# A change to a kernel

A Trainium2 kernel in raw Bass. Each change is traced through the code before it is run; then its result is given, and at the end why.

## The inputs

From the reference program:

~~~python
kernel_name = 'mk_gnn_ffn_d1_gnn_r8_cf3b71'
~~~

The reference program's inputs, by name, type and shape:

~~~text
x: float32 [12500, 256]
src: int32 [212500]
dst: int32 [212500]
L0_gnn_W1: float32 [256, 256]
L0_gnn_b1: float32 [256]
L0_gnn_W2: float32 [256, 256]
L0_gnn_b2: float32 [256]
L0_gnn_gamma1: float32 [256]
L0_gnn_beta1: float32 [256]
L0_gnn_gamma2: float32 [256]
L0_gnn_beta2: float32 [256]
L0_ffn_router_w1: float32 [256, 128]
L0_ffn_router_b1: float32 [128]
L0_ffn_router_w2: float32 [128, 6]
L0_ffn_router_b2: float32 [6]
L0_ffn_expert_w1: float32 [6, 256, 256]
L0_ffn_expert_b1: float32 [6, 256]
L0_ffn_expert_w2: float32 [6, 256, 256]
L0_ffn_expert_b2: float32 [6, 256]
L0_ffn_expert_w3: float32 [6, 256, 256]
L0_ffn_expert_b3: float32 [6, 256]
~~~

## The kernel

This version passes the check below. Parts that the changes do not touch are left out, as marked.

~~~python
from contextlib import ExitStack
import numpy as np
import concourse.bass as bass
from concourse import mybir
F32 = mybir.dt.float32
BF16 = mybir.dt.bfloat16
I32 = mybir.dt.int32
U32 = mybir.dt.uint32
ALU = mybir.AluOpType
ACT = mybir.ActivationFunctionType
AX = mybir.AxisListType
RMAX = bass.bass_isa.ReduceOp.max
RADD = bass.bass_isa.ReduceOp.add
P = 128
RB = 112
BPC = 4
CH = RB * BPC
EC = P
CPG = 4
GE = EC * CPG
WIN = 64
GWIN = 256
DCH = 16
TB = 4
TOK = P * TB
SLOTS = 8
BIG = float(1 << 20)
EPS = 1e-5
def sizes(n_nodes, n_edges):
    n_chunks = -(-n_nodes // CH)
    n_chunks += -n_chunks % 4
    n_groups = -(-n_edges // GE)
    stride = -(-n_groups // (4 * n_chunks)) * 4
    n_groups += -n_groups % (2 * stride)
    n_tables = -(-(n_groups + 4) // P)
    return n_chunks, n_groups, n_tables, stride
def wait(eng, sem, value):
    if not isinstance(value, int) or value > 0:
        eng.wait_ge(sem, value)
def hold(eng):
    eng.nop(nofuse=True)
class Chain:
    def __init__(self, eng, sem):
        self.eng, self.sem, self.base, self.n = eng, sem, 0, 0
    def begin(self, base):
        self.base, self.n = base, 0
    def step(self, instruction):
        self.n += 1
        instruction.then_inc(self.sem, 1)
        self.eng.wait_ge(self.sem, self.base + self.n)
def gnn_moe(nc, N, E, x, src, dst, W1, b1, W2, b2, gamma1, beta1, gamma2, beta2,
            rw1, rb1, rw2, rb2, ew1, eb1, ew2, eb2, ew3, eb3, out):
    D = x.shape[1]
    KH = D // P
# ... lines 55 to 57 left out
    NPAD = NCH * CH
# ... lines 59 to 62 left out
    TG = min(NT * P, NG + 32)
    TAIL = N - (NCH - 1) * CH
    PAIRS = NCH // 2
    PARTS = 3
# ... lines 67 to 81 left out
    t_dram = [nc.dram_tensor(f"messages_{n}", (NPAD, PARTS * D), BF16, kind="Internal").ap() for n in (1, 2)]
# ... lines 83 to 85 left out
    with ExitStack() as ctx:
        def sb(name, shape, dt=F32):
            return ctx.enter_context(nc.sbuf_tensor(name, shape, dt))
        def sem(name):
            return ctx.enter_context(nc.semaphore(name))
# ... lines 91 to 97 left out
        ring = sb("ring", [P, SLOTS * PARTS * D // 2])
# ... lines 99 to 106 left out
        idx_stage = sb("idx_stage", [P, 2, SLOTS], I32)
# ... lines 108 to 124 left out
        ps = ctx.enter_context(nc.psum_tensor("ps", [P, 8, 512], F32))
# ... lines 126 to 140 left out
        dstT_i, digit_i = lend(4 * TG * CPG).bitcast(I32), lend(4 * TG * CPG).bitcast(I32)
# ... lines 142 to 151 left out
        rel3 = relT.rearrange("p (g j) -> p g j", j=CPG)
        src3 = srcT.bitcast(I32).rearrange("p (g j) -> p g j", j=CPG)
        srcidx = srcT.bitcast(I32)
        dg = ring[0:NHI // 2, 0:P]
        counted_in = ring[:, P:P + 2 * NHI].rearrange("p (j h) -> p j h", j=2)
        ring_bf = ring[:, :].bitcast(BF16)
        slots = ring_bf.rearrange("p (s f) -> p s f", s=SLOTS)
# ... lines 159 to 161 left out
        y_parts = [mem[0:RB, n * PART:(n + 1) * PART].bitcast(BF16).rearrange("p (b f) -> p b f", b=BPC)
                   for mem in (ring, rows_mem) for n in range(2)]
# ... lines 164 to 204 left out
        old_ring, old_tables = Region(ring), Region(tables)
# ... lines 206 to 216 left out
        tile_rows = [old_acc.take(P, TB, ROW) for _ in range(2)]
        xT, h1T, h2T = [old_acc.take(P, KH, TOK) for _ in range(3)]
        yrow = [old_acc.take(P, TB, D) for _ in range(2)]
        fill = old_acc.take(P, TB, ROW)
        out_idx, wsel, wsel2 = old_acc.take(P, 2, TB).bitcast(I32), old_acc.take(P, 2, TB), old_acc.take(P, 2, TB)
# ... lines 222 to 232 left out
        edges_in, consts_in, w_row, dn_in, router_in = sem("edges_in"), sem("consts_in"), sem("w_row"), sem("dn_in"), sem("router_in")
# ... lines 234 to 239 left out
        deg_onehot, deg_summed, dinv_ready = sem("deg_onehot"), sem("deg_summed"), sem("dinv_ready")
# ... lines 241 to 247 left out
        got = sems("got", SLOTS)
# ... lines 249 to 275 left out
        y_biased, y_weighted, ids_ready, added = sem("y_biased"), sem("y_weighted"), sem("ids_ready"), sems("added", 2)
# ... lines 277 to 280 left out
        def nodes(ap, t):
            return ap[bass.ds(t * CH, CH), :].rearrange("(b p) f -> p b f", p=RB)
        def in_pairs(eng, body, last=PAIRS):
# ... lines 284 to 289 left out
        def turned_rows(q):
            return ps[0:RB, 2 * q:2 * q + 2, :].rearrange("p a (b f) -> p (a b) f", b=2)
# ... lines 292 to 320 left out
        deg_sums = ps[:, NT, 0:2 * (NHI + HWIN)].rearrange("p (j h) -> p j h", j=2)
        def last_banks(t):
            return 4 if t < STRIDES - 1 or (t - STRIDES) % 2 == 0 else 6
        def half(t, u):
            return (t - u) // 2 if isinstance(t, int) else t // 2
# ... lines 326 to 346 left out
        def _(sp):
# ... lines 348 to 363 left out
            def late_load(n):
                sp.dma_start(x_late[:, bass.ds(n * BPC, BPC), :], nodes(x, EARLY + n)).then_inc(late_in, 16)
# ... lines 366 to 375 left out
            sp.wait_ge(dinv_ready, 1)
            sp.dma_start(dinv_dram.rearrange("(h l) -> h l", l=P), dg[:, :]).then_inc(dn_in, 16)
            sp.wait_ge(dn_in, 16)
            sp.dma_start(dn[:, :], dinv_dram.rearrange("(n p) -> n p", p=RB)).then_inc(dn_in, 16)
# ... lines 380 to 384 left out
            def v_store(t, q):
                sp.wait_ge(lo_done[0], t + 1)
                sp.dma_start(nodes(t_dram[0], t), v_parts[q]).then_inc(stored[q], 16)
# ... lines 388 to 399 left out
            def dinv_load(t):
                wait(sp, chunks_used, t * DINV_STEP)
                sp.dma_start(dinvT[:, bass.ds(t * CH, CH)], dinv_row[:, bass.ds(t * CH, CH)].to_broadcast([P, CH])).then_inc(dinv_in, 16)
# ... lines 403 to 405 left out
            def y_store(t, q):
                sp.wait_ge(lo_done[1], t + 1)
                sp.dma_start(nodes(t_dram[1], t), y_parts[q]).then_inc(stored[q], 16)
# ... lines 409 to 445 left out
            sp.dma_start(routed[NX * XR:NX * XR + TOK, :].rearrange(whole, b=TB), fill_flat).then_inc(filled, 16)
            for tail in tails:
                sp.dma_start(routed[bass.ds(tail, TOK), :].rearrange(whole, b=TB), fill_flat).then_inc(filled, 16)
            sp.wait_ge(filled, 16 * (NX + 2))
            for q in range(XBUFS):
                sp.wait_ge(routed_out[q], 16 * 2 * B2 * len(range(q, PAIRS, XBUFS)))
            def tile_load(s, u):
                wait(sp, tile_turned, s - 1)
                wait(sp, ids_ready, s - 1)
                hold(sp)
                at = sp.value_load(tile_at_int[0:1, bass.ds(s, 1)], min_val=0, max_val=NX * XR)
                sp.dma_start(tile_rows[u].rearrange("p b f -> p (b f)"),
                             routed[bass.ds(at, TOK), :].rearrange(whole, b=TB)).then_inc(rows_in[u], 16)
            in_pairs(sp, tile_load, TILES // 2)
            for u in range(2):
                sp.wait_ge(added[u], 16 * TB * TILES // 2)
        @block.gpsimd
        def _(pool):
            pool.memset(ident[:, :], 0.0).then_inc(ident_ready, 1)
            pool.iota(iota_i, pattern=[[1, GWIN]], base=0, channel_multiplier=0).then_inc(iota_ready, 1)
            pool.iota(group_i, pattern=[[P, NT]], base=0, channel_multiplier=1).then_inc(group_ready, 1)
            pool.wait_ge(ident_ready, 1)
            pool.affine_select(out=ident[:, :], in_=ident[:, :], compare_op=ALU.not_equal, fill=1.0, base=0,
                               pattern=[[-1, P]], channel_multiplier=1).then_inc(ident_ready, 1)
            pool.memset(zeros_bf, 0.0).then_inc(ident_ready, 1)
            pool.wait_ge(span_ready, 1)
            pool.partition_all_reduce(flags[:, 1:2], flags[:, 0:1], P, RMAX).then_inc(span_all, 1)
            pool.wait_ge(deg_total, 1)
            pool.partition_all_reduce(deg_check[:, 1:2], deg_check[:, 0:1], P, RADD).then_inc(deg_checked, 1)
            def gathers(layer):
                done = layer * GATHERS
                for q in range(4):
                    pool.wait_ge(stored[q], 16 * (NCH // 4) * (layer + 1))
                def gather(i, u, first):
                    c0 = i * (2 * SLOTS) + u * SLOTS
                    pool.wait_ge(stage_ready, i * 2 + u + 1 + done // SLOTS)
                    for s in range(SLOTS):
                        wait(pool, chunks_used, c0 + s - SLOTS + 1 + done)
                        hold(pool)
                        pool.indirect_dma_start(
                            out=slots[:, s, :], out_offset=None, in_=t_dram[layer],
                            in_offset=bass.IndirectOffsetOnAxis(ap=idx_stage[:, u, s:s + 1], axis=0),
                        ).then_inc(got[s], 16)
                for u in range(2):
                    gather(0, u, True)
                if GATHERS > 2 * SLOTS:
                    with pool.Fori(1, GATHERS // (2 * SLOTS)) as i:
                        for u in range(2):
                            gather(i, u, False)
            gathers(L1)
            def keep_y(t, u):
                pool.wait_ge(y_ready, t + 1)
                hold(pool)
                pool.tensor_copy(acc[:, :, bass.ds(t * CH, CH)], ybuf[u]).then_inc(y_kept, 1)
            in_pairs(pool, keep_y)
            gathers(L2)
            pool.wait_ge(agg_done, 2)
            pool.iota(iota_pb, pattern=[[RB, B2]], base=0, channel_multiplier=1).then_inc(masks_made, 1)
            pool.memset(tri_f, 1.0).then_inc(masks_made, 1)
            pool.wait_ge(masks_made, 2)
            pool.affine_select(out=tri_f, in_=tri_f, compare_op=ALU.is_gt, fill=0.0, base=0, pattern=[[1, RB]],
                               channel_multiplier=-1).then_inc(masks_made, 1)
            def route(i, q):
                pool.wait_ge(rows_ready, i + 1)
                hold(pool)
                for c in range(2):
                    for b in range(B2):
                        pool.indirect_dma_start(
                            out=routed, out_offset=bass.IndirectOffsetOnAxis(ap=addr_int[:, q, c, b:b + 1], axis=0),
                            in_=xrow[q][:, b, :], in_offset=None).then_inc(routed_out[q], 16)
            with pool.Fori(0, PAIRS // XBUFS) as j:
                for q in range(XBUFS):
                    route(j * XBUFS + q, q)
            for i in range(PAIRS - PAIRS % XBUFS, PAIRS):
                route(i, i % XBUFS)
            for u in range(2):
                pool.wait_ge(x1_out[u], 16 * PAIRS)
            def add_rows(s, u):
                pool.wait_ge(y_weighted, s + 1)
                wait(pool, added[1 - u], 16 * TB * (half(s - 1, 1 - u) + 1) if not isinstance(s, int) or s > 0 else 0)
                hold(pool)
                for b in range(TB):
                    pool.indirect_dma_start(
                        out=out, out_offset=bass.IndirectOffsetOnAxis(ap=out_idx[:, u, b:b + 1], axis=0),
                        in_=yrow[u][:, b, :], in_offset=None, compute_op=ALU.add).then_inc(added[u], 16)
                    pool.wait_ge(added[u], 16 * TB * half(s, u) + 16 * b + 16)
                    hold(pool)
            in_pairs(pool, add_rows, TILES // 2)
        @block.scalar
        def _(act):
            act.wait_ge(dst_turned, 1)
            for n in range(NT):
                ng = min(P, TG - n * P)
                turned = ps[:, NT + n, :].rearrange("p (j g) -> p g j", j=CPG)
                last = act.activation(src3[:, n * P:n * P + ng, :], turned[:, 0:ng, :], ACT.Copy)
            last.then_inc(src_kept, 1)
            unused = rbuf[0:RB, 0, :, :]
            row_steps = Chain(act, row_chain)
            def row_stats(t, u):
                row_steps.begin(t * 3)
                act.wait_ge(stat_x_in[u], 16 * (half(t, u) + 1))
                wait(act, stats_done, t)
                hold(act)
                for b in range(BPC):
                    last = act.activation(unused[:, b, :], xbuf[0:RB, u, b, :], ACT.Identity, accum_out=ln_part[:, 0, b:b + 1])
                row_steps.step(last)
                hold(act)
                act.activation(ln_mean[:, bass.ds(t * BPC, BPC)], ln_part[:, 0, :], ACT.Copy, scale=1.0 / D)
                row_steps.step(act.activation(ln_part[:, 1, :], ln_part[:, 0, :], ACT.Copy, scale=-1.0 / D))
                hold(act)
                for b in range(BPC):
                    last = act.activation(unused[:, b, :], xbuf[0:RB, u, b, :], ACT.Square, bias=ln_part[:, 1, b:b + 1],
                                          accum_out=ln_part[:, 2, b:b + 1])
                row_steps.step(last)
                hold(act)
                act.activation(ln_tmp[:, 0, bass.ds(t * BPC, BPC)], ln_part[:, 2, :], ACT.Copy, scale=1.0 / D).then_inc(stats_done, 1)
            in_pairs(act, row_stats, EARLY // 2)
            act.wait_ge(root_wanted, 1)
            act.activation(dg, dg, ACT.Sqrt).then_inc(root_done, 1)
            act.wait_ge(root_wanted, 2)
            act.activation(ln_rstd[:, :], ln_tmp[:, 0, :], ACT.Sqrt).then_inc(root_done, 1)
            def v_high(t, q):
                act.wait_ge(v_ready, t + 1)
                wait(act, stored[q], 16 * (t // 4))
                hold(act)
                act.activation(v_parts[q][:, :, 0:D], v_row[q], ACT.Copy).then_inc(hi_done[0], 1)
            def v_middle(t, q):
                act.wait_ge(r1_done[0], t + 1)
                hold(act)
                act.activation(v_parts[q][:, :, D:2 * D], v_left[q], ACT.Copy).then_inc(mid_done[0], 1)
            def v_keep(t, q):
                act.wait_ge(v_turned, t + 1)
                hold(act)
                act.activation(acc[:, :, bass.ds(t * CH, CH)], ps[:, 2 * q:2 * q + KH, 0:CH], ACT.Copy).then_inc(v_kept, 1)
            def v_step(t, q):
                ends = isinstance(t, int)
                if not ends or t > 0:
                    v_middle(t - 1, (q - 1) % 4)
                if not ends or t + 1 < NCH:
                    v_high(t + 1, (q + 1) % 4)
                v_keep(t, q)
            v_high(0, 0)
            in_fours(act, v_step)
            v_middle(NCH - 1, 3)
            def aggregate(layer):
                done = layer * GATHERS
                def stage(i, u):
                    wait(act, chunks_used, (i - 1) * (2 * SLOTS) + u * SLOTS + SLOTS + done)
                    hold(act)
                    act.activation(idx_stage[:, u, :], srcidx[:, bass.ds(i * (2 * SLOTS) + u * SLOTS, SLOTS)],
                                   ACT.Copy).then_inc(stage_ready, 1)
                def stages(i):
                    for u in range(2):
                        stage(i, u)
                def add_bias(t):
                    act.wait_ge(lin_scaled[layer], t + 1)
                    hold(act)
                    for k in range(KH):
                        last = act.activation(acc[:, k, bass.ds(t * CH, CH)], lin_tmp[:, k, :], ACT.Identity,
                                              bias=vec[:, 3 * layer, k:k + 1])
                    last.then_inc(lin_biased[layer], 1)
                def stride_end(g):
                    if not isinstance(g, int) or g >= 3:
                        add_bias(g - 3)
                with act.If(bad == 0):
                    strides(act, stages, stride_end)
                    for t in range(max(STRIDES - 3, 0), NCH):
                        add_bias(t)
                with act.Else():
                    stages(0)
                    with act.Fori(1, NG // 4) as i:
                        stages(i)
                    with act.Fori(0, NCH) as t:
                        add_bias(t)
                act.wait_ge(bn_var, layer + 1)
                act.activation(bn_sc[:, 0, :], bn_sc[:, 1, :], ACT.Sqrt).then_inc(bn_sd, 1)
            act.wait_ge(src_kept, 1)
            act.wait_ge(consts_in, 16 * NCONST)
            act.wait_ge(flag_ready, 1)
            bad = act.value_load(bad_int[0:1, 0:1], min_val=0, max_val=1)
            aggregate(L1)
            act.wait_ge(bn_ready, 1)
            def relu(t):
                for k in range(KH):
                    part = acc[:, k, bass.ds(t * CH, CH)]
                    last = act.activation(part, part, ACT.Relu, bias=bn_sc[:, 3, k:k + 1], scale=bn_sc[:, 2, k:k + 1])
                last.then_inc(relu_done, 1)
            def y_step(t, q):
                ends = isinstance(t, int)
                if not ends or t > 0:
                    act.wait_ge(r1_done[1], t)
                    hold(act)
                    act.activation(y_parts[(q - 1) % 4][:, :, D:2 * D], turned_rows((q - 1) % 4), ACT.Copy).then_inc(mid_done[1], 1)
# ... lines 639 to 641 left out
                act.activation(y_parts[q][:, :, 0:D], turned_rows(q), ACT.Copy).then_inc(hi_done[1], 1)
# ... lines 643 to 648 left out
            act.activation(y_parts[3][:, :, D:2 * D], turned_rows(3), ACT.Copy).then_inc(mid_done[1], 1)
# ... lines 650 to 653 left out
            def norm_x(t, u, par):
# ... lines 655 to 657 left out
                for b in range(BPC):
                    at = t * BPC + b
                    last = act.activation(xhat[u][:, b, :], x_in[par][u][:, b, :], ACT.Identity,
                                          bias=ln_bias[:, bass.ds(at, 1)], scale=ln_rstd[:, bass.ds(at, 1)])
# ... lines 662 to 671 left out
            def batch_norm2(t, u):
                wait(act, z_turned, t - 1)
                hold(act)
                for k in range(KH):
                    last = act.activation(zb[u][:, k, :], acc[:, k, bass.ds(t * CH, CH)], ACT.Identity,
                                          bias=bn_sc[:, 3, k:k + 1], scale=bn_sc[:, 2, k:k + 1])
                last.then_inc(zb_done, 1)
            def keep_xfT(t):
# ... lines 680 to 682 left out
                act.activation(xfT, ps[:, 4:4 + KH, 0:CH], ACT.Copy).then_inc(xfT_done, 1)
            def router_hidden(t):
# ... lines 685 to 687 left out
                act.activation(rhT, ps[:, 6, 0:CH], ACT.Relu, bias=rb1_sb[:, 0:1]).then_inc(rhT_done, 1)
# ... lines 689 to 722 left out
            def take_expert(s, u, part):
# ... lines 724 to 731 left out
                e = act.value_load(tile_e_int[0:1, bass.ds(s, 1)], min_val=0, max_val=NX - 1)
                c0, c1 = ((0, EA), (EA, EA + EB))[part]
                hold(act)
                act.activation(we[u][:, c0:c1].unsqueeze(1), wx[:, bass.ds(e, 1), c0:c1], ACT.Copy).then_inc(done, 1)
            def keep_xT(s):
                wait(act, l1_done, 2 * s)
                act.wait_ge(tile_turned, s + 1)
                hold(act)
                act.activation(xT, ps[:, 0:KH, :], ACT.Copy).then_inc(xT_done, 1)
            def hidden(layer, s, u):
                done, used, hT, bank, out_sem = ((l1_done, (l2_done, 2 * s), h1T, 2, h1_act),
                                                 (l2_done, (l3_done, s), h2T, 4, h2_act))[layer]
                wait(act, *used)
                act.wait_ge(done, 2 * s + 1)
                hold(act)
                bias = we[u][:, 2 * KH * D + layer * KH:2 * KH * D + layer * KH + 1]
                act.activation(hT[:, 0, :], ps[:, bank, :], ACT.Relu, bias=bias).then_inc(out_sem, 1)
            def tile(s, u, next1, next2):
                hidden(1, s, u)
                if next2:
                    take_expert(s + 2, u, 0)
                if next1:
                    hidden(0, s + 1, 1 - u)
                    take_expert(s + 1, 1 - u, 1)
                if next2:
                    keep_xT(s + 2)
            take_expert(0, 0, 0)
            take_expert(1, 1, 0)
            take_expert(0, 0, 1)
            keep_xT(0)
            hidden(0, 0, 0)
            keep_xT(1)
            tiles(act, tile)
        @block.vector
        def _(dve):
            chain = Chain(dve, dve_chain)
            step = chain.step
            dve.wait_ge(iota_ready, 1)
            dve.tensor_copy(iota_bf[:, :], iota_i).then_inc(iota_bf_ready, 1)
            dve.wait_ge(edges_in, 32)
            dve.tensor_copy(src_f, src_i)
            step(dve.tensor_copy(dst_f, dst_i))
            dve.memset(marker[:, 0, 3:4], 0.0).then_inc(edges_ready, 1)
            step(dve.tensor_scalar(tmp_f, dst_f, 0.0, BIG, ALU.is_lt, ALU.mult))
            step(dve.tensor_tensor(tmp_f, tmp_f, dst_f, ALU.add))
            step(dve.tensor_reduce(wlo[:, :], tmp_f, AX.X, ALU.min))
            step(dve.tensor_reduce(whi[:, :], dst_f, AX.X, ALU.max))
            step(dve.tensor_scalar(wlo[:, :], wlo[:, :], float(WMAX), None, ALU.min))
            step(dve.tensor_tensor(whi[:, :], whi[:, :], wlo[:, :], ALU.subtract))
            dve.wait_ge(group_ready, 1)
            step(dve.tensor_copy(group_f, group_i))
            step(dve.tensor_scalar(group_lo, group_f, CH / STRIDE, -float(CH), ALU.mult, ALU.add))
            step(dve.tensor_scalar(group_lo, group_lo, float(WMAX), None, ALU.min))
            step(dve.tensor_tensor(group_lo, wlo[:, :], group_lo, ALU.is_lt))
            step(dve.scalar_tensor_tensor(out=whi[:, :], in0=group_lo, scalar=BIG, in1=whi[:, :], op0=ALU.mult, op1=ALU.add))
            dve.tensor_reduce(flags[:, 0:1], whi[:, :], AX.X, ALU.max).then_inc(span_ready, 1)
            dve.wait_ge(span_all, 1)
            step(dve.tensor_scalar(flags[:, 2:3], flags[:, 1:2], float(WIN), None, ALU.is_lt))
            step(dve.tensor_scalar(flags[:, 3:4], flags[:, 2:3], -1.0, 1.0, ALU.mult, ALU.add))
            dve.tensor_copy(bad_int[:, :], flags[:, 3:4]).then_inc(flag_ready, 1)
            step(dve.tensor_scalar(wlo[:, :], wlo[:, :], flags[:, 2:3], None, ALU.mult))
            dve.tensor_copy(w_int[:, :], wlo[:, :]).then_inc(w_ready, 1)
            def keep_table(table):
                for n in range(NT):
                    ng = min(P, TG - n * P)
                    turned = ps[:, n, :].rearrange("p (j g) -> p g j", j=CPG)
                    last = dve.tensor_copy(table[:, n * P:n * P + ng, :], turned[:, 0:ng, :])
                return last
            dve.wait_ge(dst_turned, 1)
            for n in range(NT):
                last = dve.tensor_scalar(dst_f[:, n, :], dst_f[:, n, :], wlo[:, n:n + 1], None, ALU.subtract)
            last.then_inc(rel_ready, 1)
            keep_table(dstT_i.rearrange("p (g j) -> p g j", j=CPG)).then_inc(dst_kept, 1)
            dve.wait_ge(dst_kept, 1)
            step(dve.tensor_scalar(digit_i, dstT_i, LOW - 1, None, ALU.bitwise_and))
            step(dve.tensor_copy(loT, digit_i))
            step(dve.tensor_scalar(digit_i, dstT_i, LOW.bit_length() - 1, None, ALU.arith_shift_right))
            dve.tensor_copy(hiT, digit_i)
            dve.wait_ge(iota_bf_ready, 1)
            dve.wait_ge(ident_ready, 2)
            dve.tensor_reduce(parity, ident[:, :].rearrange("p (l j) -> p j l", j=2), AX.X, ALU.add)
            step(dve.tensor_copy(iota_rep, iota_bf[:, 0:max(NHI, LOW)].unsqueeze(2).to_broadcast([P, max(NHI, LOW), DCH])))
            dve.wait_ge(tables_turned, 1)
            keep_table(rel3).then_inc(tables_ready, 1)
            dve.wait_ge(w_row, 48)
            first_w = w_all[:, 0:NG].rearrange("p (b g) -> p b g", g=BASE_GROUPS)[:, :, 0]
            step(dve.tensor_scalar(base_i, first_w, LOW.bit_length() - 1, None, ALU.arith_shift_right))
            step(dve.tensor_copy(base_f, base_i))
            by_base = "p (b c) -> p b c"
            dve.tensor_tensor(hrT[:, 0:NG * CPG].rearrange(by_base, b=NBASE), hiT[:, 0:NG * CPG].rearrange(by_base, b=NBASE),
                              base_f.unsqueeze(2).to_broadcast([P, NBASE, DBASE * DCH]), ALU.subtract).then_inc(base_ready, 1)
            dve.wait_ge(base_ready, 1)
            def deg_step(d, u, high, oh, before):
                wait(dve, deg_summed, before)
                width = oh.shape[1]
                here = bass.ds(d * DCH, DCH)
                pairs = [P, DCH // 2, LOW, 2]
                dve.tensor_tensor(oh_lo[u], iota_rep[:, 0:LOW, 0:2].unsqueeze(1).to_broadcast(pairs),
                                  loT[:, here].rearrange("p (a j) -> p a j", j=2).unsqueeze(2).to_broadcast(pairs), ALU.is_equal)
                dve.tensor_tensor(oh, iota_rep[:, 0:width, :],
                                  high[:, here].unsqueeze(1).to_broadcast([P, width, DCH]), ALU.is_equal).then_inc(deg_onehot, 1)
            def fast_steps(b):
                for u in range(DBASE):
# ... lines 835 to 865 left out
            dve.tensor_scalar(dg, ps[0:NHI // 2, NT + 1, 0:P], 1.0, None, ALU.add).then_inc(root_wanted, 1)
            dve.wait_ge(root_done, 1)
            dve.reciprocal(dg, dg).then_inc(dinv_ready, 1)
# ... lines 869 to 881 left out
            def aggregate(run):
                def sums(at, width):
                    return acc[:, :, bass.ds(at, width)]
                def partial(u, width):
                    return ps[:, 2 * u:2 * u + KH, 0:width]
                def product_done(n):
                    wait(dve, chunks_used, n * CPG + run * GATHERS if not isinstance(n, int) or n > 0 else 0)
                def make_onehot(g, u):
                    for j in range(CPG):
                        last = dve.tensor_scalar(onehot[:, u, j, 0:WIN], iota_bf[:, 0:WIN],
                                                 relT[:, bass.ds(g * CPG + j, 1)], None, ALU.is_equal)
                    last.then_inc(oh_fast[run], 1)
                def fast(g, u):
# ... lines 895 to 897 left out
                    w = dve.value_load(wrow[0:1, bass.ds(g, 1)], min_val=0, max_val=WMAX)
# ... lines 899 to 901 left out
                def general(g):
                    dve.wait_ge(rk_gen[run], g * (NW + 1) + 1)
                    hold(dve)
                    dve.tensor_copy(relk[:, :], relT[:, bass.ds(g * CPG, CPG)]).then_inc(rk_gen[run], 1)
# ... lines 906 to 921 left out
                def scale(t, bank=4):
# ... lines 923 to 926 left out
                    part = dinvT[:, bass.ds(t * CH, CH)].unsqueeze(1).to_broadcast([P, KH, CH])
                    dve.tensor_tensor(lin_tmp, ps[:, bank:bank + KH, 0:CH], part, ALU.mult).then_inc(lin_scaled[run], 1)
                def stats(t, width=CH):
                    dve.wait_ge(lin_biased[run], t + 1)
                    hold(dve)
                    for k in range(KH):
                        last = dve.bn_stats(bnst[:, k, bass.ds(t, 1), :].rearrange("p o s -> p (o s)"),
                                            acc[:, k, bass.ds(t * CH, width)])
# ... lines 935 to 938 left out
                def stride_end(g):
                    if not isinstance(g, int) or g >= 2:
                        scale(g - 2)
                    if not isinstance(g, int) or g >= 3:
                        stats(g - 3)
                with dve.If(bad == 0):
                    make_onehot(0, 0)
                    strides(dve, fours, stride_end)
                    dve.wait_ge(ev_fast[run], NG)
                    dve.memset(marker[:, run, 3:4], 0.0).then_inc(agg_done, 1)
                    for t in range(max(STRIDES - 2, 0), NCH):
                        if t > 0:
                            stats(t - 1)
                        scale(t, last_banks(t))
                with dve.Else():
                    dve.memset(marker[:, run, 0:1], 0.0).then_inc(mm_gen[run], 1)
                    dve.memset(marker[:, run, 1:2], 0.0).then_inc(ev_gen[run], 1)
                    dve.memset(marker[:, run, 4:5], 0.0).then_inc(rk_gen[run], 1)
                    with dve.Fori(0, NG) as g:
                        general(g)
                    dve.wait_ge(ev_gen[run], NG * NW + 1)
                    dve.memset(marker[:, run, 3:4], 0.0).then_inc(agg_done, 1)
                    scale(0)
                    with dve.Fori(1, NCH) as t:
                        stats(t - 1)
                        scale(t)
                step(stats(NCH - 1, TAIL))
                for k in range(KH):
                    last = dve.bn_aggr(bn_mv[:, k, :], bnst[:, k, :, :].rearrange("p t s -> p (t s)"))
                step(last)
                dve.tensor_scalar(bn_sc[:, 1, :], bn_mv[:, :, 1], EPS, None, ALU.add).then_inc(bn_var, 1)
                dve.wait_ge(bn_sd, run + 1)
                step(dve.reciprocal(bn_sc[:, 1, :], bn_sc[:, 0, :]))
                step(dve.tensor_tensor(bn_sc[:, 2, :], vec[:, 3 * run + 1, :], bn_sc[:, 1, :], ALU.mult))
                step(dve.tensor_tensor(bn_sc[:, 3, :], bn_mv[:, :, 0], bn_sc[:, 2, :], ALU.mult))
                dve.tensor_tensor(bn_sc[:, 3, :], vec[:, 3 * run + 2, :], bn_sc[:, 3, :], ALU.subtract).then_inc(bn_ready, 1)
            dve.wait_ge(dn_turned, 1)
            step(dve.tensor_copy(dcol[:, :], ps[0:RB, 7, 0:NBLK]))
            step(dve.tensor_tensor(dcol[:, :], dcol[:, :], ln_rstd[:, :], ALU.mult))
            def v_rows(t, q):
                dve.wait_ge(x_in_sem[q], 16 * (t // 4 + 1))
                hold(dve)
                for b in range(BPC):
                    at = t * BPC + b
                    last = dve.tensor_scalar(v_row[q][:, b, :], v_row[q][:, b, :], ln_mean[:, bass.ds(at, 1)],
                                             dcol[:, bass.ds(at, 1)], ALU.subtract, ALU.mult)
                last.then_inc(v_ready, 1)
            def v_rest(t, q):
                dve.wait_ge(hi_done[0], t + 1)
                wait(dve, lo_done[0], t - 3)
                dve.tensor_tensor(v_left[q], v_row[q], v_parts[q][:, :, 0:D], ALU.subtract).then_inc(r1_done[0], 1)
            def v_low(t, q):
                dve.wait_ge(mid_done[0], t + 1)
                dve.tensor_tensor(v_parts[q][:, :, 2 * D:3 * D], v_left[q], v_parts[q][:, :, D:2 * D],
                                  ALU.subtract).then_inc(lo_done[0], 1)
            def v_step(t, q):
                ends = isinstance(t, int)
                if not ends or t + 1 < NCH:
                    v_rows(t + 1, (q + 1) % 4)
                v_rest(t, q)
                if not ends or t > 0:
                    v_low(t - 1, (q - 1) % 4)
            v_rows(0, 0)
            in_fours(dve, v_step)
            v_low(NCH - 1, 3)
            dve.wait_ge(consts_in, 16 * NCONST)
            dve.wait_ge(v_kept, NCH)
            aggregate(L1)
            def y_cols(t, u):
                dve.wait_ge(relu_done, t + 1)
                wait(dve, y_turned, t - 1)
                wait(dve, y_kept, t - 1)
                dve.tensor_tensor(ybuf[u], acc[:, :, bass.ds(t * CH, CH)],
                                  dinvT[:, bass.ds(t * CH, CH)].unsqueeze(1).to_broadcast([P, KH, CH]), ALU.mult).then_inc(y_ready, 1)
# ... lines 1013 to 1043 left out
            def x1_rows(t, u, par):
# ... lines 1045 to 1047 left out
                rows = ps[0:RB, 2 * u:2 * u + 2, :].rearrange("p a (b f) -> p (a b) f", b=2)
# ... lines 1049 to 1051 left out
                wait(dve, x1_out[u], 16 * half(t, u))
# ... lines 1053 to 1088 left out
            def route1(i):
                route_steps.begin(i * ROUTE_STEPS - (PLACE_STEPS if not isinstance(i, int) or i > 0 and late(i - 1) else 0))
                dve.wait_ge(lg_mm, i * 2 + 2)
                logits = ps[0:RB, 7, 0:B2 * 8].rearrange("p (b n) -> p b n", b=B2)[:, :, 0:NX]
# ... lines 1093 to 1120 left out
            def places(i):
                dve.wait_ge(ranked, i + 1)
                ranks = ps[0:RB, 7, RANKS:RANKS + B2 * NX].rearrange("p (b e) -> p b e", e=NX)
# ... lines 1124 to 1159 left out
            step(dve.tensor_scalar(fill[:, :, D:D + 1], iota_pb[:, 0:1].unsqueeze(1).to_broadcast([P, TB, 1]),
# ... lines 1161 to 1163 left out
            dve.tensor_copy(count, ps[0:1, 7, 0:NX])
# ... lines 1165 to 1185 left out
            def hidden(layer, s, u):
                done, used, hT, bank, out_sem = ((l1_done, (l2_done, 2 * s), h1T, 3, h1_dve),
                                                 (l2_done, (l3_done, s), h2T, 5, h2_dve))[layer]
                wait(dve, *used)
                dve.wait_ge(done, 2 * s + 2)
                bias = we[u][:, 2 * KH * D + layer * KH + 1:2 * KH * D + layer * KH + 2]
                dve.tensor_scalar(hT[:, 1, :], ps[:, bank, :], bias, 0.0, ALU.add, ALU.max).then_inc(out_sem, 1)
            def keep_ids(s, u):
                dve.wait_ge(rows_in[u], 16 * (half(s, u) + 1))
                dve.wait_ge(expert_a, s + 1)
                wait(dve, added[u], 16 * TB * half(s, u))
# ... lines 1197 to 1201 left out
                dve.scalar_tensor_tensor(out=wsel2[:, u, :], in0=columns[3], scalar=number, in1=columns[2],
                                         op0=ALU.not_equal, op1=ALU.mult)
                dve.tensor_copy(out_idx[:, u, :], columns[0]).then_inc(ids_ready, 1)
            def y_rows(s, u):
                dve.wait_ge(ids_ready, s + 1)
                dve.tensor_tensor(wsel[:, u, :], wsel[:, u, :], wsel2[:, u, :], ALU.add)
                dve.wait_ge(l3_done, s + 1)
                wait(dve, added[u], 16 * TB * half(s, u))
                dve.wait_ge(expert_b, s + 1)
                rows = ps[:, 6:8, :].rearrange("p a (b f) -> p (a b) f", b=2)
                bias = we[u][:, EA + KH * D:EA + EB].unsqueeze(1).to_broadcast([P, TB, D])
                hold(dve)
                dve.tensor_tensor(yrow[u], rows, bias, ALU.add).then_inc(y_biased, 1)
                dve.wait_ge(y_biased, s + 1)
                hold(dve)
                for b in range(TB):
                    last = dve.tensor_scalar(yrow[u][:, b, :], yrow[u][:, b, :], wsel[:, u, b:b + 1], None, ALU.mult)
                last.then_inc(y_weighted, 1)
            def tile(s, u, next1, next2):
                hidden(1, s, u)
                if next1:
                    hidden(0, s + 1, 1 - u)
                y_rows(s, u)
                if next1:
                    keep_ids(s + 1, 1 - u)
            keep_ids(0, 0)
            hidden(0, 0, 0)
            tiles(dve, tile)
        @block.tensor
        def _(pe):
            def turn(out, in_, last_sem=None):
                n = in_.shape[0]
                return pe.transpose(out, in_, ident[0:n, 0:n])
            def turn_table(table, bank):
                for n in range(NT):
                    for j in range(CPG):
                        last = turn(ps[:, bank + n, j * P:(j + 1) * P], table[:, n, j * P:(j + 1) * P])
                return last
            pe.wait_ge(ident_ready, 2)
            pe.wait_ge(edges_ready, 1)
            turn_table(dst_f, 0)
            turn_table(src_f, NT).then_inc(dst_turned, 1)
            pe.wait_ge(rel_ready, 1)
            pe.wait_ge(dst_kept, 1)
            turn_table(dst_f, 0).then_inc(tables_turned, 1)
            pe.wait_ge(src_kept, 1)
            pe.wait_ge(ident_ready, 3)
            pe.wait_ge(base_ready, 1)
            def deg_zeros(start):
                return pe.matmul(ps[:, NT, 0:2 * (NHI + HWIN)], zeros_bf, zeros_bf[:, 0:1].to_broadcast([P, 2 * (NHI + HWIN)]),
                                 start=start, stop=not start)
            def pair_product(u, j, oh, at, start, stop):
                return pe.matmul(deg_sums[:, :, at], oh_lo[u][:, j, :, :].rearrange("p w j -> p (w j)"),
                                 oh[:, :, 2 * j:2 * j + 2].rearrange("p w j -> p j w"), start=start, stop=stop)
            deg_zeros(True)
            with pe.Fori(0, NBASE) as b:
                base = pe.value_load(base_i[0:1, bass.ds(b, 1)], min_val=0, max_val=NHI - 1)
                for k in range(DBASE):
                    pe.wait_ge(deg_onehot, b * DBASE + k + 1)
                    hold(pe)
                    for j in range(DCH // 2):
                        last = pair_product(k, j, oh_win[k], bass.ds(base, HWIN), False, False)
                    last.then_inc(deg_summed, 1)
                hold(pe)
            deg_zeros(False).then_inc(deg_summed, 1)
            pe.wait_ge(deg_flag, 1)
            uncounted = pe.value_load(deg_bad[0:1, 0:1], min_val=0, max_val=1)
            def deg_product(d, u, first=False, final=False):
                pe.wait_ge(deg_onehot, DSTEPS + d + 1)
                hold(pe)
                for j in range(DCH // 2):
                    last = pair_product(u, j, oh_hi[u], slice(0, NHI), first and j == 0, final and j == DCH // 2 - 1)
                last.then_inc(deg_summed, 1)
# ... lines 1275 to 1284 left out
            for c in range(2):
                for j in range(2):
                    last = pe.matmul(ps[0:NHI // 2, NT + 1, c * LOW:(c + 1) * LOW],
# ... lines 1288 to 1293 left out
            def aggregate(run):
                done = run * GATHERS
                def product(u, ohu, j, s, width):
                    for k in range(KH):
                        for n in range(PARTS):
                            last = pe.matmul(ps[:, 2 * u + k, 0:width], slots[:, s, n * D + k * P:n * D + (k + 1) * P],
# ... lines 1300 to 1302 left out
                def landed(s, use):
                    pe.wait_ge(got[s], 16 * (use + done // SLOTS + 1))
                def fast(i, q):
# ... lines 1306 to 1308 left out
                    for j in range(CPG):
                        s = (q * CPG + j) % SLOTS
                        landed(s, i * 2 + (q * CPG + j) // SLOTS)
# ... lines 1312 to 1324 left out
                def lin_part(t, m, bank=4):
                    for k in range(KH):
                        last = pe.matmul(ps[:, bank + m, 0:CH], wconv[:, run, k, m * P:(m + 1) * P],
                                         acc[:, k, bass.ds(t * CH, CH)], start=k == 0, stop=k == KH - 1)
# ... lines 1329 to 1364 left out
            pe.wait_ge(dn_in, 32)
            turn(ps[0:RB, 7, 0:NBLK], dn[:, :]).then_inc(dn_turned, 1)
            def v_turn(t, q):
                pe.wait_ge(v_ready, t + 1)
                wait(pe, v_kept, t - 3)
                for b in range(BPC):
                    for k in range(KH):
                        last = turn(ps[:, 2 * q + k, b * RB:(b + 1) * RB], v_row[q][:, b, k * P:(k + 1) * P])
# ... lines 1373 to 1377 left out
            def y_turn(t, q):
                pe.wait_ge(y_ready, t + 1)
                wait(pe, lo_done[1], t - 3)
                for b in range(BPC):
                    for k in range(KH):
                        at = (b % 2) * D + k * P
                        last = turn(ps[0:RB, 2 * q + b // 2, at:at + P], ybuf[q % 2][:, k, b * RB:(b + 1) * RB])
# ... lines 1385 to 1390 left out
            def turn_z(t, u):
# ... lines 1392 to 1394 left out
                for b in range(BPC):
                    for k in range(KH):
                        at = (b % 2) * D + k * P
                        last = turn(ps[0:RB, 2 * u + b // 2, at:at + P], zb[u][:, k, b * RB:(b + 1) * RB])
                last.then_inc(z_turned, 1)
            def router(t, u, q):
# ... lines 1401 to 1403 left out
                for b in range(BPC):
                    for k in range(KH):
                        last = turn(ps[:, 4 + k, b * RB:(b + 1) * RB], xrow[q][:, u * BPC + b, k * P:(k + 1) * P])
                last.then_inc(x_turned, 1)
            def router_mm(t):
# ... lines 1409 to 1411 left out
                for k in range(KH):
                    last = pe.matmul(ps[:, 6, 0:CH], rw1_sb[:, k, :], xfT[:, k, :], start=k == 0, stop=k == KH - 1)
                last.then_inc(rh_done, 1)
            def router_logits(t, u):
# ... lines 1416 to 1418 left out
                for b in range(BPC):
                    at = (u * BPC + b) * 8
                    last = pe.matmul(ps[0:RB, 7, at:at + NX], rhT[:, b * RB:(b + 1) * RB], rw2_sb, start=True, stop=True)
                last.then_inc(lg_mm, 1)
            def rank(i):
# ... lines 1424 to 1428 left out
                pe.matmul(ps[0:RB, 7, RANKS:RANKS + B2 * NX], tri_bf, every, start=True, stop=False)
                pe.matmul(ps[0:RB, 7, RANKS:RANKS + B2 * NX], ones_bf[:, 0:RB], run_bf.unsqueeze(1).to_broadcast([RB, B2, NX]),
                          start=False, stop=False)
                for b in range(B2 - 1):
                    n = B2 - 1 - b
                    last = pe.matmul(ps[0:RB, 7, RANKS + (b + 1) * NX:RANKS + B2 * NX], ones_bf[:, 0:RB],
# ... lines 1435 to 1457 left out
            pe.matmul(ps[:, 7, 0:NX], ones_bf, run_bf, start=True, stop=True).then_inc(counted, 1)
            pe.wait_ge(tiles_known, 1)
            def turn_tile(s, u):
                pe.wait_ge(rows_in[u], 16 * (half(s, u) + 1))
                wait(pe, xT_done, s)
                hold(pe)
                for b in range(TB):
                    for k in range(KH):
                        last = turn(ps[:, k, b * P:(b + 1) * P], tile_rows[u][:, b, k * P:(k + 1) * P])
                last.then_inc(tile_turned, 1)
            def hidden(layer, s, u):
                if layer == 0:
                    pe.wait_ge(xT_done, s + 1)
                    pe.wait_ge(expert_a, s + 1)
                    rhs, done, free, bank = xT, l1_done, (h1_act, h1_dve), 2
                else:
                    pe.wait_ge(h1_act, s + 1)
                    pe.wait_ge(h1_dve, s + 1)
                    rhs, done, free, bank = h1T, l2_done, (h2_act, h2_dve), 4
# ... lines 1477 to 1479 left out
                for m in range(KH):
                    for k in range(KH):
                        last = pe.matmul(ps[:, bank + m, :], w_of(u, layer, k, m * P, (m + 1) * P), rhs[:, k, :],
                                         start=k == 0, stop=k == KH - 1)
                    last.then_inc(done, 1)
            def rows_out(s, u):
# ... lines 1486 to 1490 left out
                for b in range(TB):
                    for k in range(KH):
                        last = pe.matmul(ps[:, 6 + b // 2, (b % 2) * D:(b % 2 + 1) * D], h2T[:, k, b * P:(b + 1) * P],
# ... lines 1494 to 1529 left out
    args.append(nc.dram_tensor("out_0_dram", shape, _mybir.dt.float32, kind="ExternalOutput").ap())
# ... lines 1531 to 1533 left out
~~~

## The check

Each version is built for the chip and then run in the instruction-level simulator with its race detector on. The run must end, and the outputs must be finite and agree with the reference within bounds. A version can fail by a data race, a semaphore race, a deadlock, NaN or inf, wrong values, a read of memory that it has not written, or a refusal by the build. The simulator fills memory that was never written with NaN and refuses most reads of bytes that still belong to an earlier tile.

## Change 1, to the kernel above

~~~diff
--- before.py
+++ after.py
@@ -528,8 +528,6 @@
                     pool.indirect_dma_start(
                         out=out, out_offset=bass.IndirectOffsetOnAxis(ap=out_idx[:, u, b:b + 1], axis=0),
                         in_=yrow[u][:, b, :], in_offset=None, compute_op=ALU.add).then_inc(added[u], 16)
-                    pool.wait_ge(added[u], 16 * TB * half(s, u) + 16 * b + 16)
-                    hold(pool)
             in_pairs(pool, add_rows, TILES // 2)
         @block.scalar
         def _(act):
~~~

### Trace

1. The diff has one hunk, in the gpsimd block, `add_rows`. Two lines leave the `for b in range(TB)` loop: `pool.wait_ge(added[u], 16 * TB * half(s, u) + 16 * b + 16)` and its `hold(pool)`. Touched: semaphores `added[0]` and `added[1]`, the DRAM tensor `out`, and the source buffers `yrow[u]` and `out_idx[:, u, :]`. Shapes and indices stay.

2. Counts before and after. TB is 4, so each tile adds 4 × 16 = 64 to `added[u]`. For s=0, u=0 the removed waits were 16, 32, 48, 64. Now four accumulating DMAs are issued back to back. For s=1, u=1, the remaining wait is `added[0] >= 64*(half(0,0)+1)` = 64. For s=2, u=0 it is `added[1] >= 64*(half(1,1)+1)` = 64. A middle trip, s=6, needs `added[1] >= 64*(half(5,1)+1)` = 192, which is all of tiles 1, 3 and 5.

3. Can a wait on `added` now be met by the wrong increments? Four DMAs share one semaphore in flight, and an intermediate value would not say which landed. The surviving waits ask only for multiples of 64. Tile s+2 cannot issue until `added[1-u]` shows all of tile s+1, and tile s+1 was issued only after all of tile s. So at each threshold no DMA beyond it has been issued. The last trip is covered by the sync engine's `sp.wait_ge(added[u], 16 * TB * TILES // 2)`, again a full total. No semaphore race follows.

4. Do the vector writers overwrite the sources early? `y_rows` has `wait(dve, added[u], 16 * TB * half(s, u))` before `yrow[u]` is written. `keep_ids` has the same wait before `out_idx[:, u, :]`. For s=2 both ask for 64, the whole of tile 0. The sources hold still during all four DMAs.

5. Is the removed `hold(pool)` needed elsewhere? The next `add_rows` has its own waits and `hold(pool)` ahead of its DMAs. Nothing in the loop needs the removed nop for a register. Deadlock is not introduced either, since only waits leave and every increment remains.

6. What orders the four accumulates on `out` among themselves? Each carries `compute_op=ALU.add` and a target of `out` by `out_idx[:, u, b:b+1]`. The Trainium skill's page "DMA: Bandwidth & Descriptors" says that an accumulate reads its destination and writes it later with nothing holding the bytes, even on one ring, and that the completion semaphore must be waited for. The common gpsimd queue therefore closes nothing. What remains is whether the four index columns ever name the same row.

7. Real rows: a tile is taken for one expert by `tile_e_int`, and a token should appear once in one expert's list. The printed lines do not show a collision between real rows. The two experts of one token fall into different tiles, which the cross-tile wait of step 2 orders.

8. Padding rows: `fill[:, :, D:D + 1]` is built from `iota_pb[:, 0:1].unsqueeze(1).to_broadcast([P, TB, 1])`. The iota with `channel_multiplier=1` puts p in column 0. The scalar operands are left out, but the broadcast makes the result equal for b = 0, 1, 2, 3 on each partition. `fill_flat` goes to `routed[NX * XR:NX * XR + TOK]` and to each expert tail. `tile_load` may take `at` up to NX*XR, so a wholly unused tile loads this block. `keep_ids` copies `columns[0]` to `out_idx`; its definition is left out, and column D is the index column on the evident reading.

9. By hand for such a tile: partition 5 names one row r in all four columns. DMA b=0 reads and adds into r; b=1 does the same with no wait between, and so do b=2 and b=3. A partly filled tile repeats the tail rows. The DMA takes no bounds argument, so these rows are accesses to `out`, not dropped ones.

10. Could zero weights hide it? The padding contributes zero, so a simulator that applies each DMA whole would still give right numbers. The race concerns unordered accesses, not the value added.

11. Does the surviving scatter into `routed` show that unordered scatters are tolerated? `route` issues 2*B2 DMAs with no wait between, but those are plain writes meant for distinct slots. They do not have the repeated rows of step 8, so the comparison does not clear `out`.

12. Weighing: semaphore counts, source reuse and termination close. The unordered read-modify-write of the same `out` rows by consecutive b does not. The forecast is a data race on `out`; the remaining doubt is how finely the detector follows indirect destinations.

Verdict before the run: it fails with a data race (chance of passing: 17 in 100).

### Result

The version failed with a data race.

~~~text
RaceCondition: Single-core race (core 0)
READ(out_0_dram) without proper synchronization with prior op WRITE(out_0_dram) that updates added1 to 16, but this READ only waited on added1 >= 0. Both are SDMA packets (numbered per (queue, engine) ring, over the whole run, in the order their producers registered them): prior is packet #3556 on SWDGE queue 0 (qPoolDynamic) engine 8; current is packet #3557 on SWDGE queue 0 (qPoolDynamic) engine 8: same ring (engine 8), but no packet from #3556 up to (not including) #3557 carries DMB, and a bit on the later packet itself orders nothing before it. Remedy: DMB on the earlier packet (or one bet [cut]
Prior Instruction I-1452 :  PL DMACopy out=[dt.float32@out_0_dram_set:[[256, 12672], [1, 256]]] in=[dt.float32@acc_set+20552:[[25088, 128], [1, 256]], dt.int32@acc_set+22620:[[25088, 128], [1, 1]], R[Pool_last_index_1450]] queue=qPoolDynamic mode=Copy oob_is_err=True cce_op=AluOpType.add single_packet=False ant_dge_precooked=False  update:S[added1]+=16
Current Instruction I-1455 :  PL DMACopy out=[dt.float32@out_0_dram_set:[[256, 12672], [1, 256]]] in=[dt.float32@acc_set+20808:[[25088, 128], [1, 256]], dt.int32@acc_set+22621:[[25088, 128], [1, 1]], R[Pool_last_index_1453]] queue=qPoolDynamic mode=Copy oob_is_err=True cce_op=AluOpType.add single_packet=False ant_dge_precooked=False  update:S[added1]+=16
~~~

## Why change 1 failed

Another version passed the same check. Against the failing version (the hunks that bear on the fault; 8 others are left out):

~~~diff
--- before.py
+++ after.py
@@ -528,6 +528,8 @@
                     pool.indirect_dma_start(
                         out=out, out_offset=bass.IndirectOffsetOnAxis(ap=out_idx[:, u, b:b + 1], axis=0),
                         in_=yrow[u][:, b, :], in_offset=None, compute_op=ALU.add).then_inc(added[u], 16)
+                    pool.wait_ge(added[u], 16 * TB * half(s, u) + 16 * b + 16)
+                    hold(pool)
             in_pairs(pool, add_rows, TILES // 2)
         @block.scalar
         def _(act):
~~~

The message names two consecutive accumulates of one `add_rows` trip: I-1452 reads `acc_set+20552` with index `acc_set+22620`, and I-1455 reads `acc_set+20808` with index `acc_set+22621`. The steps are 256 elements, one `yrow` row, and one `out_idx` column. The prior brings `added1` to 16 from 0, so these are b=0 and b=1 on u=1, in that slot's first trip, s=1.

Both add into `out`, so the second reads its destination there, and the message sets that read against the first's write. The change removed `pool.wait_ge(added[u], 16 * TB * half(s, u) + 16 * b + 16)`, which at b=0 asked for 16. What remains before I-1455 asks nothing of `added1`, hence "only waited on added1 >= 0". Sharing the queue does not help: the message says no DMB separates the two packets on engine 8. The rule comes from the message and from the Trainium skill's DMA page, which has a later accumulate wait for the earlier one's semaphore.

Restoring the wait and `hold(pool)` cures the ordering. On a chip, harm needs two columns naming one row, with a nonzero addition or another value at stake. The skill page says such an addition is lost. The lines filling the padding index and weight are left out, so chip harm is unclear; not run.

The trace in hindsight. The forecast was right. Step 6 decided it: accumulates into the same rows on one queue stay unordered without a completion wait or an explicit drain between them. Recounted: waits 16, 32, 48, 64; s=2 asks 64; s=6 asks 64 × 3 = 192. 

Step 8 rests on left-out lines for the fill scalars and `columns[0]`, and step 9 builds on it. Step 10's zero weight rests on left-out lines too, as does step 7 on how rows are placed. The result answers the closing doubt only in part: the detector reports this pair of indirect destinations, but the message does not say whether it compared their rows. It does not show that padding made the rows coincide, since the printed pattern covers all 12672 rows. That it fired on tile 1 rather than tile 0 is unexplained by the message.

To carry over. When a wait is removed between indirect DMAs that accumulate into one tensor, check whether another completion wait separates each consecutive pair; a shared queue does not, and correct semaphore totals between tiles say nothing about pairs inside a tile.
